# A change to a kernel

A Trainium2 kernel in Tile for eight cores. Each change is traced through the code before it is run; then its result is given, and at the end why.

## The inputs

From the reference program:

~~~python
kernel_name = 'mk_sandwich_d1_jaxref_r4_ddfb4d'
~~~

The reference program's inputs, by name, type and shape, before any split over the cores:

~~~text
L0_attn_hidden_states: bfloat16 [16, 512, 256]
L0_attn_ln_gamma: bfloat16 [256]
L0_attn_ln_beta: bfloat16 [256]
L0_attn_W_qkv: bfloat16 [768, 256]
L0_attn_b_qkv: bfloat16 [768]
L0_attn_W_out: bfloat16 [256, 256]
L0_attn_b_out: bfloat16 [256]
L0_ffn_router_kernel_DE: bfloat16 [256, 8]
L0_ffn_kernel_gating_EDF: bfloat16 [8, 256, 512]
L0_ffn_kernel_up_EDF: bfloat16 [8, 256, 512]
L0_ffn_kernel_down_EFD: bfloat16 [8, 512, 256]
~~~

## The kernel

This version passes the check below.

~~~python
from contextlib import ExitStack
import concourse.bass as bass
from concourse import mybir
from concourse.masks import make_identity
F = mybir.ActivationFunctionType
A = mybir.AluOpType
BF = mybir.dt.bfloat16
F32 = mybir.dt.float32
I32 = mybir.dt.int32
X = mybir.AxisListType.X
ET = mybir.EngineType
PSUM = bass.MemoryType.PSUM
EPS = 1e-5
SAFE = 310.0
def input_shard_spec():
    return {"L0_attn_hidden_states": (("core_a", "core_b", "hbm"), None, None)}
def rsqrt(nc, pool, v, n, name):
    sh = pool.tile([128, n], I32, name=name + "_sh")
    y = pool.tile([128, n], F32, name=name + "_y")
    t = pool.tile([128, n], F32, name=name + "_t")
    nc.vector.tensor_single_scalar(sh[:], v.bitcast(I32), 1, A.arith_shift_right)
    nc.vector.tensor_scalar(y[:].bitcast(I32), sh[:], -1.0, float(0x5F3759DF), A.mult, A.add)
    for _ in range(3):
        nc.vector.tensor_tensor(t[:], y[:], y[:], A.mult)
        nc.vector.scalar_tensor_tensor(t[:], t[:], -0.5, v, A.mult, A.mult)
        nc.vector.scalar_tensor_tensor(y[:], t[:], 1.5, y[:], A.add, A.mult)
    return y
def weave(streams):
    left = [[iter(s), n, 0] for s, n in streams]
    while left:
        one = min(left, key=lambda z: (z[2] + 1) / z[1])
        try:
            next(one[0])
            one[2] += 1
        except StopIteration:
            left.remove(one)
def kernel(tc, ins, outs):
    nc = tc.nc
    x_in = ins["L0_attn_hidden_states"]
    out = outs[0]
    with ExitStack() as es:
        cst = es.enter_context(tc.tile_pool(name="cst", bufs=1))
        wk = es.enter_context(tc.tile_pool(name="wk", bufs=2))
        pp = es.enter_context(tc.tile_pool(name="pp", bufs=1, space=PSUM))
        def ps(tag, bufs, shape, dt=F32):
            return pp.tile(shape, dt, tag=tag, bufs=bufs, name=tag)
        rot = lambda shape, dt=F32: ps("rot", 2, shape, dt)
        sbig = lambda shape, dt=F32: ps("s", 2, shape, dt)
        ctp = lambda shape, dt=F32: ps("ct", 1, shape, dt)
        yp = lambda shape, dt=F32: ps("y", 1, shape, dt)
        x = cst.tile([128, 8, 256], BF, name="x")
        xf = x_in.rearrange("b s h -> (b s) h").rearrange("(t p) h -> p t h", p=128)
        wq = cst.tile([128, 6, 256], BF, name="wq")
        wqv = ins["L0_attn_W_qkv"].rearrange("(t p) h -> p t h", p=128)
        nc.sync.dma_start(out=x[:, 0:4, :], in_=xf[:, 0:4, :])
        nc.scalar.dma_start(out=wq[:], in_=wqv)
        nc.sync.dma_start(out=x[:, 4:8, :], in_=xf[:, 4:8, :])
        wo = cst.tile([128, 2, 256], BF, name="wo")
        nc.scalar.dma_start(out=wo[:], in_=ins["L0_attn_W_out"].rearrange("(t p) h -> p t h", p=128))
        gb = cst.tile([128, 2, 2], BF, name="gb")
        bqp = cst.tile([128, 8], BF, name="bqp")
        bv = cst.tile([128, 2], BF, name="bv")
        rt = cst.tile([128, 2, 8], BF, name="rt")
        bo = cst.tile([1, 256], BF, name="bo")
        nc.vector.memset(bqp[:], 0.0)
        bqv = ins["L0_attn_b_qkv"]
        with nc.allow_non_contiguous_dma(reason="small vectors"):
            nc.gpsimd.dma_start(out=gb[:, 0, :], in_=ins["L0_attn_ln_gamma"].rearrange("(c p) -> p c", p=128))
            nc.gpsimd.dma_start(out=gb[:, 1, :], in_=ins["L0_attn_ln_beta"].rearrange("(c p) -> p c", p=128))
            for g in range(4):
                nc.gpsimd.dma_start(
                    out=bqp[32 * g : 32 * g + 16, :],
                    in_=bqv[0:512].rearrange("(t g d) -> g d t", g=4, d=16)[g],
                )
            nc.sync.dma_start(out=bv[:], in_=bqv[512:768].rearrange("(c p) -> p c", p=128))
            nc.sync.dma_start(out=rt[:], in_=ins["L0_ffn_router_kernel_DE"].rearrange("(c p) e -> p c e", p=128))
        nc.sync.dma_start(out=bo[:], in_=ins["L0_attn_b_out"][None, :])
        wg = cst.tile([128, 8, 2, 512], BF, name="wg")
        wu = cst.tile([128, 8, 2, 512], BF, name="wu")
        wd = cst.tile([128, 8, 4, 256], BF, name="wd")
        for e in range(8):
            nc.sync.dma_start(out=wg[:, e], in_=ins["L0_ffn_kernel_gating_EDF"][e].rearrange("(c p) f -> p c f", p=128))
            nc.sync.dma_start(out=wu[:, e], in_=ins["L0_ffn_kernel_up_EDF"][e].rearrange("(c p) f -> p c f", p=128))
            nc.sync.dma_start(out=wd[:, e], in_=ins["L0_ffn_kernel_down_EFD"][e].rearrange("(c p) f -> p c f", p=128))
        idb = cst.tile([128, 128], BF, name="idb")
        make_identity(nc, idb[:])
        idf = cst.tile([128, 128], F32, name="idf")
        make_identity(nc, idf[:])
        ones = cst.tile([1, 128], BF, name="ones")
        nc.gpsimd.memset(ones[:], 1.0)
        io = cst.tile([128, 1], I32, name="io")
        nc.gpsimd.iota(io[:], pattern=[[0, 1]], base=0, channel_multiplier=1)
        io2 = cst.tile([128, 1], I32, name="io2")
        nc.vector.tensor_single_scalar(io2[:], io[:], 31, A.bitwise_and)
        bko = cst.tile([128, 1], F32, name="bko")
        nc.vector.tensor_scalar(bko[:], io2[:], 16.0, None, A.is_equal)
        grp = cst.tile([128, 1], I32, name="grp")
        nc.vector.tensor_single_scalar(grp[:], io[:], 5, A.arith_shift_right)
        low = cst.tile([128, 1], F32, name="low")
        nc.vector.tensor_scalar(low[:], io2[:], 16.0, None, A.is_lt)
        sel = cst.tile([128, 32], BF, name="sel")
        nc.vector.memset(sel[:], 0.0)
        for g in range(4):
            nc.vector.tensor_scalar(sel[:, g : g + 1], grp[:], float(g), low[:, 0:1], A.is_equal, A.mult)
        gbf = cst.tile([128, 2, 2], F32, name="gbf")
        nc.vector.tensor_copy(gbf[:], gb[:])
        bqf = cst.tile([128, 8], F32, name="bqf")
        nc.vector.tensor_copy(bqf[:], bqp[:])
        rtf = cst.tile([128, 2, 8], F32, name="rtf")
        nc.vector.tensor_copy(rtf[:], rt[:])
        nc.vector.tensor_scalar(bqf[:, 4:8], bqf[:, 4:8], bko[:, 0:1], None, A.add)
        wT = cst.tile([128, 2, 8, 4, 32], BF, name="wT")
        nc.vector.memset(wT[:, :, :, :, 16:32], 0.0)
        wvT = cst.tile([128, 2, 256], BF, name="wvT")
        woT = cst.tile([128, 2, 256], BF, name="woT")
        QT = cst.tile([128, 4, 1024], BF, name="QT")
        KT = cst.tile([128, 4, 1024], BF, name="KT")
        va = cst.tile([128, 8, 16, 32], BF, name="va")
        nc.vector.memset(va[:, :, :, 17:32], 0.0)
        nc.vector.memset(va[:, :, :, 16:17], 1.0)
        for c in range(2):
            p = sbig([128, 6, 128], BF)
            for o in range(6):
                nc.tensor.transpose(p[:, o, :], wq[:, o, 128 * c : 128 * c + 128], idb[:])
            nc.scalar.activation(
                wT[:, c, :, :, 0:16],
                p[:, 0:4, :].rearrange("p o (t g s) -> p (o t) g s", g=4, s=16),
                F.Copy,
            )
            nc.scalar.activation(wvT[:, c, :].rearrange("p (o s) -> p o s", o=2), p[:, 4:6, :], F.Copy)
        st = cst.tile([128, 8, 6], F32, name="st")
        mv = cst.tile([128, 8, 2], F32, name="mv")
        xn = cst.tile([128, 8, 256], BF, name="xn")
        xa = cst.tile([128, 8, 256], F32, name="xa")
        xnT = cst.tile([128, 2, 1024], BF, name="xnT")
        btot = cst.tile([128, 256], F32, name="btot")
        flags = cst.tile([1, 2], I32, name="flags")
        def ln1(b):
            t0 = 4 * b
            for t in range(t0, t0 + 4):
                nc.vector.bn_stats(st[:, t, :], x[:, t, :])
                nc.vector.bn_aggr(mv[:, t, :], st[:, t, :])
            ve = cst.tile([128, 4], F32, name=f"ve{b}")
            nc.vector.tensor_scalar_add(ve[:], mv[:, t0 : t0 + 4, 1], EPS)
            r1 = rsqrt(nc, cst, ve[:], 4, f"r1{b}")
            v2 = cst.tile([128, 4], F32, name=f"v2{b}")
            nc.vector.tensor_tensor(v2[:], r1[:], r1[:], A.mult)
            nc.vector.tensor_tensor(v2[:], v2[:], mv[:, t0 : t0 + 4, 1], A.mult)
            nc.vector.tensor_scalar_add(v2[:], v2[:], EPS)
            r2 = rsqrt(nc, cst, v2[:], 4, f"r2{b}")
            r12 = cst.tile([128, 4], F32, name=f"r12{b}")
            nc.vector.tensor_tensor(r12[:], r1[:], r2[:], A.mult)
            for i in range(4):
                t = t0 + i
                nc.vector.tensor_scalar(xn[:, t, :], x[:, t, :], mv[:, t, 0:1], r12[:, i : i + 1], A.subtract, A.mult)
            return r1
        def xa_of(b, r1):
            for i in range(4):
                t = 4 * b + i
                nc.gpsimd.tensor_scalar(xa[:, t, :], x[:, t, :], mv[:, t, 0:1], r1[:, i : i + 1], A.subtract, A.mult)
                nc.gpsimd.tensor_tensor(xa[:, t, :], xa[:, t, :], btot[:], A.add)
        def qkv(b):
            sl = slice(512 * b, 512 * b + 512)
            for c in range(2):
                p = rot([128, 512], BF)
                for t in range(4):
                    nc.tensor.transpose(p[:, 128 * t : 128 * t + 128], xn[:, 4 * b + t, 128 * c : 128 * c + 128], idb[:])
                nc.scalar.activation(
                    xnT[:, c, sl], p[:], F.Identity, bias=gbf[:, 1, c : c + 1], scale=gbf[:, 0, c : c + 1]
                )
            yield
            nqk = ctp([128, 512]), yp([128, 512])
            for t in range(4):
                for k in range(2):
                    p = rot([128, 512])
                    for c in range(2):
                        nc.tensor.matmul(
                            p[:], wT[:, c, 4 * k + t].rearrange("p g s -> p (g s)"), xnT[:, c, sl], start=(c == 0), stop=(c == 1)
                        )
                    dst = (QT, KT)[k]
                    nc.scalar.activation(dst[:, t, sl], p[:], F.Identity, bias=bqf[:, 4 * k + t : 4 * k + t + 1])
                    sq = wk.tile([128, 512], BF, name="sq")
                    nc.vector.tensor_tensor(sq[:], dst[:, t, sl], dst[:, t, sl], A.mult)
                    nc.tensor.matmul(nqk[k][32 * t : 32 * t + 32, :], sel[:], sq[:], start=True, stop=True, tile_position=(0, 32 * t))
                    yield
            mm = wk.tile([128, 2], F32, name="mm")
            for k in range(2):
                nc.vector.tensor_reduce(mm[:, k : k + 1], nqk[k][:], X, A.max)
            nc.vector.tensor_tensor(mm[:, 0:1], mm[:, 0:1], mm[:, 1:2], A.mult)
            pm = rot([128, 128])
            nc.tensor.transpose(pm[0:1, :], mm[:, 0:1], idf[:])
            m1 = wk.tile([1, 1], F32, name="m1")
            nc.vector.tensor_reduce(m1[:], pm[0:1, :], X, A.max)
            nc.vector.tensor_scalar(flags[:, b : b + 1], m1[:], SAFE * SAFE, None, A.is_gt)
            yield
            for kp in range(2):
                p = rot([128, 2, 256])
                for j in range(2):
                    kt = 2 * kp + j
                    for c in range(2):
                        nc.tensor.matmul(
                            p[:, j, :], xnT[:, c, 512 * b + 128 * kt : 512 * b + 128 * kt + 128], wvT[:, c, :],
                            start=(c == 0), stop=(c == 1), skip_group_check=True,
                        )
                nc.scalar.activation(
                    va[:, 4 * b + 2 * kp : 4 * b + 2 * kp + 2, :, 0:16], p[:].rearrange("p j (h d) -> p j h d", d=16), F.Copy
                )
                yield
        def guard(b):
            sl = slice(512 * b, 512 * b + 512)
            unsafe = nc.values_load(flags[0:1, b : b + 1], engines=[ET.PE, ET.DVE], min_val=0, max_val=1)
            with tc.If(unsafe > 0):
                for qt in range(4):
                    q0 = 512 * b + 128 * qt
                    for t in range(4):
                        nm = wk.tile([128, 128], BF, name="nm")
                        nc.vector.memset(nm[:], 0.0)
                        for g in range(4):
                            p = rot([128, 512])
                            nc.tensor.matmul(
                                p[:], QT[32 * g : 32 * g + 16, t, q0 : q0 + 128], KT[32 * g : 32 * g + 16, t, sl], start=True, stop=True
                            )
                            nc.vector.tensor_reduce(nm[:, 32 * g + 16 : 32 * g + 17], p[:], X, A.max, negate=True)
                        pt = rot([128, 128], BF)
                        nc.tensor.transpose(pt[:], nm[:], idb[:])
                        nc.vector.tensor_tensor(QT[:, t, q0 : q0 + 128], QT[:, t, q0 : q0 + 128], pt[:], A.add)
        x1 = xa
        res = cst.tile([128, 8, 256], BF, name="res")
        st8 = {}
        def attn(i):
            b, q0 = i // 2, 256 * i
            cts = wk.tile([128, 4, 256], BF, name="cts")
            pend = []
            def av():
                ct, t, kp, pts = pend.pop(0)
                for j in range(2):
                    for g in range(4):
                        nc.tensor.matmul(
                            ct[32 * g : 32 * g + 32, t % 2, :],
                            va[:, 4 * b + 2 * kp + j, 4 * t + g, :],
                            pts[g // 2][:, g % 2, j, :],
                            start=(kp == 0 and j == 0 and t % 2 == 0),
                            stop=(kp == 1 and j == 1),
                            skip_group_check=True,
                            tile_position=(0, 32 * g),
                        )
                if t % 2 == 1 and kp == 1:
                    nc.scalar.activation(cts[:, t - 1 : t + 1, :], ct[:], F.Copy)
            ct = None
            for t in range(4):
                for kp in range(2):
                    pts = []
                    for gp in range(2):
                        s = sbig([128, 2, 2, 256])
                        for j in range(2):
                            k0 = 512 * b + 128 * (2 * kp + j)
                            for gg in range(2):
                                g = 2 * gp + gg
                                nc.tensor.matmul(
                                    s[:, gg, j, :], KT[32 * g : 32 * g + 32, t, k0 : k0 + 128],
                                    QT[32 * g : 32 * g + 32, t, q0 : q0 + 256], start=True, stop=True,
                                )
                        pt = wk.tile([128, 2, 2, 256], BF, name="pt", bufs=6)
                        nc.scalar.activation(pt[:], s[:], F.Exp, scale=0.25)
                        pts.append(pt)
                        if gp == 0 and pend:
                            av()
                        yield
                    if t % 2 == 0 and kp == 0:
                        ct = ctp([128, 2, 256])
                    pend.append((ct, t, kp, pts))
            av()
            st8[i] = cts
        def post(i):
            cts = st8.pop(i)
            ctx = wk.tile([128, 2, 16, 16], BF, name="ctx")
            p = rot([128, 2, 16, 32], BF)
            for q in range(2):
                for t in range(4):
                    nc.tensor.transpose(
                        p[:, q, 4 * t : 4 * t + 4, :].rearrange("p h d -> p (h d)"), cts[:, t, 128 * q : 128 * q + 128], idb[:]
                    )
            rc = wk.tile([128, 2, 16], F32, name="rc")
            nc.vector.reciprocal(rc[:], p[:, :, :, 16])
            nc.vector.tensor_tensor(ctx[:], p[:, :, :, 0:16], rc[:].unsqueeze(3).to_broadcast([128, 2, 16, 16]), A.mult)
            yield
            p = rot([128, 2, 2, 128], BF)
            for c in range(2):
                for q in range(2):
                    nc.tensor.transpose(p[:, c, q, :], ctx[:, q, 8 * c : 8 * c + 8, :].rearrange("p h d -> p (h d)"), idb[:])
            cT = wk.tile([128, 2, 2, 128], BF, name="cT")
            nc.vector.tensor_copy(cT[:], p[:])
            yield
            po = rot([128, 2, 256])
            for q in range(2):
                for c in range(2):
                    nc.tensor.matmul(po[:, q, :], cT[:, c, q, :], woT[:, c, :], start=(c == 0), stop=(c == 1), skip_group_check=True)
            tt_ = wk.tile([128, 2, 256], F32, name="tt_")
            nc.vector.tensor_tensor(tt_[:], po[:], xa[:, 2 * i : 2 * i + 2, :], A.add)
            yield
            def stats(src, nm):
                m = wk.tile([128, 2, 2], F32, name=nm + "m")
                s6 = wk.tile([128, 2, 6], F32, name=nm + "s")
                for q in range(2):
                    nc.vector.bn_stats(s6[:, q, :], src[:, q, :])
                    nc.vector.bn_aggr(m[:, q, :], s6[:, q, :])
                v = wk.tile([128, 2], F32, name=nm + "v")
                nc.vector.tensor_scalar_add(v[:], m[:, :, 1], EPS)
                return m, rsqrt(nc, wk, v[:], 2, nm + "r")
            st8["stats"] = stats
            m, r = stats(tt_, "la")
            for q in range(2):
                nc.vector.tensor_scalar(tt_[:, q, :], tt_[:, q, :], m[:, q, 0:1], r[:, q : q + 1], A.subtract, A.mult)
            x1b = x1[:, 2 * i : 2 * i + 2, :]
            nc.vector.tensor_tensor(x1b, tt_[:], x[:, 2 * i : 2 * i + 2, :], A.add)
            yield
            m, r = stats(x1b, "lb")
            xf2 = wk.tile([128, 2, 256], F32, name="xf2", bufs=1)
            for q in range(2):
                nc.vector.tensor_scalar(xf2[:, q, :], x1[:, 2 * i + q, :], m[:, q, 0:1], r[:, q : q + 1], A.subtract, A.mult)
            yield
            p = rot([128, 2, 256])
            for q in range(2):
                for c in range(2):
                    nc.tensor.transpose(p[:, c, 128 * q : 128 * q + 128], xf2[:, q, 128 * c : 128 * c + 128], idf[:])
            xTf = wk.tile([128, 2, 256], F32, name="xTf", bufs=1)
            nc.vector.tensor_copy(xTf[:], p[:])
            xT = wk.tile([128, 2, 256], BF, name="xT")
            nc.scalar.activation(xT[:], p[:], F.Copy)
            yield
            pl = rot([128, 2, 8])
            for q in range(2):
                for c in range(2):
                    nc.tensor.matmul(
                        pl[:, q, :], xTf[:, c, 128 * q : 128 * q + 128], rtf[:, c, :], start=(c == 0), stop=(c == 1), skip_group_check=True
                    )
            lg = wk.tile([128, 2, 8], F32, name="lg")
            nc.vector.tensor_copy(lg[:], pl[:])
            m8 = wk.tile([128, 2, 8], F32, name="m8")
            for q in range(2):
                nc.vector.max(m8[:, q, :], lg[:, q, :])
            yield
            ngl = wk.tile([128, 2, 8], F32, name="ngl")
            nc.vector.tensor_tensor(ngl[:], lg[:], m8[:, :, 0:1].to_broadcast([128, 2, 8]), A.subtract)
            ex = wk.tile([128, 2, 8], F32, name="ex")
            nc.scalar.activation(ex[:], ngl[:], F.Exp)
            dd = wk.tile([128, 2, 2], F32, name="dd")
            nc.vector.tensor_tensor(dd[:, :, 0], m8[:, :, 1], m8[:, :, 0], A.subtract)
            e2 = wk.tile([128, 2], F32, name="e2")
            nc.scalar.activation(e2[:], dd[:, :, 0], F.Exp)
            sm = wk.tile([128, 2], F32, name="sm")
            nc.vector.tensor_reduce(sm[:], ex[:], X, A.add)
            rs = wk.tile([128, 2], F32, name="rs")
            nc.vector.reciprocal(rs[:], sm[:])
            nc.vector.scalar_tensor_tensor(dd[:, :, 1], e2[:], 1.0, rs[:], A.subtract, A.mult)
            ed = wk.tile([128, 2], F32, name="ed")
            nc.scalar.activation(ed[:], dd[:, :, 1], F.Exp)
            yield
            w1 = wk.tile([128, 2, 1], F32, name="w1")
            nc.vector.tensor_scalar(w1[:, :, 0], ed[:], 1.0, 2.0, A.add, A.mult)
            nc.vector.reciprocal(w1[:], w1[:])
            w2 = wk.tile([128, 2, 1], F32, name="w2")
            nc.vector.tensor_scalar(w2[:], w1[:], -1.0, 0.5, A.mult, A.add)
            o1 = wk.tile([128, 2, 8], F32, name="o1")
            o2 = wk.tile([128, 2, 8], F32, name="o2")
            wts = wk.tile([128, 2, 8], BF, name="wts")
            bc = lambda a: a.to_broadcast([128, 2, 8])
            nc.vector.tensor_tensor(o1[:], lg[:], bc(m8[:, :, 0:1]), A.is_equal)
            nc.vector.tensor_tensor(o2[:], lg[:], bc(m8[:, :, 1:2]), A.is_equal)
            nc.vector.tensor_tensor(o1[:], o1[:], bc(w1[:]), A.mult)
            nc.vector.tensor_tensor(o2[:], o2[:], bc(w2[:]), A.mult)
            nc.vector.tensor_tensor(wts[:], o1[:], o2[:], A.add)
            yield
            wbc = wk.tile([128, 8, 256], BF, name="wbc", bufs=1)
            xw = wk.tile([128, 8, 2, 256], BF, name="xw", bufs=1)
            for e2_ in range(4):
                p = rot([128, 2, 256])
                for ee in range(2):
                    e = 2 * e2_ + ee
                    for q in range(2):
                        nc.tensor.matmul(
                            p[:, ee, 128 * q : 128 * q + 128], wts[:, q, e : e + 1].to_broadcast([128, 128]), idb[:], start=True, stop=True
                        )
                nc.scalar.activation(wbc[:, 2 * e2_ : 2 * e2_ + 2, :], p[:], F.Copy)
                for ee in range(2):
                    e = 2 * e2_ + ee
                    nc.gpsimd.tensor_tensor(xw[:, e], xT[:], wbc[:, e : e + 1, :].to_broadcast([128, 2, 256]), A.mult)
                yield
            st8[("f", i)] = (xT, xw)
        def ffn(i):
            xT, xw = st8.pop(("f", i))
            y = yp([128, 2, 256])
            for e in range(8):
                hh = wk.tile([128, 4, 256], BF, name="hh")
                for fp in range(2):
                    pg = rot([128, 2, 256])
                    pu = rot([128, 2, 256])
                    for w, src, p in ((wg, xT[:], pg), (wu, xw[:, e], pu)):
                        for ff in range(2):
                            f = 2 * fp + ff
                            for c in range(2):
                                nc.tensor.matmul(
                                    p[:, ff, :], w[:, e, c, 128 * f : 128 * f + 128], src[:, c, :],
                                    start=(c == 0), stop=(c == 1), skip_group_check=True,
                                )
                    th = wk.tile([128, 2, 256], BF, name="th")
                    nc.scalar.activation(th[:], pg[:], F.Tanh, scale=0.5)
                    a_ = wk.tile([128, 2, 256], BF, name="a_")
                    nc.vector.scalar_tensor_tensor(a_[:], th[:], 1.0, pg[:], A.add, A.mult)
                    nc.vector.tensor_tensor(hh[:, 2 * fp : 2 * fp + 2, :], a_[:], pu[:], A.mult)
                    yield
                for q in range(2):
                    for f in range(4):
                        nc.tensor.matmul(
                            y[:, q, :], hh[:, f, 128 * q : 128 * q + 128], wd[:, e, f, :],
                            start=(e == 0 and q == 0 and f == 0), stop=(e == 7 and f == 3), skip_group_check=True,
                        )
                yield
            m, r = st8["stats"](y, "lc")
            t_ = wk.tile([128, 2, 256], F32, name="yn", bufs=1)
            for q in range(2):
                nc.vector.tensor_scalar(t_[:, q, :], y[:, q, :], m[:, q, 0:1], r[:, q : q + 1], A.subtract, A.mult)
                nc.vector.tensor_tensor(res[:, 2 * i + q, :], t_[:, q, :], x1[:, 2 * i + q, :], A.add)
            yield
        def run(g):
            for _ in g:
                pass
        r1 = ln1(0)
        run(qkv(0))
        for c in range(2):
            p = rot([128, 2, 128], BF)
            for o in range(2):
                nc.tensor.transpose(p[:, o, :], wo[:, o, 128 * c : 128 * c + 128], idb[:])
            nc.vector.tensor_copy(woT[:, c, :].rearrange("p (o s) -> p o s", o=2), p[:])
        guard(0)
        def misc():
            r1b = ln1(1)
            yield
            pb = rot([128, 256])
            for c in range(2):
                nc.tensor.matmul(pb[0:1, :], bv[:, c : c + 1], woT[:, c, :], start=(c == 0), stop=False)
            nc.tensor.matmul(pb[0:1, :], ones[0:1, 0:1], bo[:], start=False, stop=True)
            bt = cst.tile([1, 256], F32, name="bt")
            nc.vector.tensor_copy(bt[:], pb[0:1, :])
            bhi = cst.tile([1, 256], BF, name="bhi")
            nc.vector.tensor_copy(bhi[:], bt[:])
            blo = cst.tile([1, 256], BF, name="blo")
            nc.vector.tensor_tensor(blo[:], bt[:], bhi[:], A.subtract)
            pb2 = rot([128, 256])
            nc.tensor.matmul(pb2[:], ones[:], bhi[:], start=True, stop=False)
            nc.tensor.matmul(pb2[:], ones[:], blo[:], start=False, stop=True)
            nc.vector.tensor_copy(btot[:], pb2[:])
            xa_of(0, r1)
            yield
            yield from qkv(1)
            xa_of(1, r1b)
        every = [cst.tile([128, 8, 512], BF, name=f"every{i}") for i in range(4)]
        of = out.rearrange("b s h -> (b s) h").rearrange("(r i t p) h -> i p r t h", p=128, t=2, i=4)
        def chain(*gs):
            for g in gs:
                yield from g
        with tc.collective(replica_groups=[list(range(8))], shared_outs=[t[:] for t in every], sems=4) as cc:
            incs = []
            def send(i):
                incs.append(
                    cc.remote_dma_broadcast_einops(
                        every[i][:], res[:, 2 * i : 2 * i + 2, :].rearrange("p t h -> p (t h)"),
                        remote_sem=cc.sems[i], repeat="R p f -> S p R f",
                    )
                )
            def recv(i):
                cc.wait_inc(cc.sems[i], incs[i], acquire=[every[i][:]])
                for t in range(2):
                    nc.sync.dma_start(
                        out=of[i, :, :, t, :], in_=every[i][:].rearrange("p r (t h) -> p r t h", h=256)[:, :, t, :]
                    )
            weave([(attn(0), 16), (misc(), 14)])
            run(post(0))
            weave([(attn(1), 16), (ffn(0), 25)])
            send(0)
            run(post(1))
            guard(1)
            weave([(attn(2), 16), (ffn(1), 25)])
            send(1)
            recv(0)
            run(post(2))
            weave([(attn(3), 16), (ffn(2), 25)])
            send(2)
            recv(1)
            run(post(3))
            run(ffn(3))
            send(3)
            recv(2)
            recv(3)
~~~

## The check

Each version is built for the chip and then run in the instruction-level simulator with its race detector on. The run must end, and the outputs must be finite and agree with the reference within bounds. A version can fail by a data race, a semaphore race, a deadlock, NaN or inf, wrong values, a read of memory that it has not written, or a refusal by the build. The simulator fills memory that was never written with NaN and refuses most reads of bytes that still belong to an earlier tile. Tile gives a tile its slot at its first write; tiles of one tag take their slots in the order in which the code first writes them, while other ready work may be reordered; a deadlock over slots is found when the kernel is built. The race detector takes semaphore waits and drains, with what follows from them, as order. Queue order serves between TensorE's matmuls and transposes, except in the row-tile case below; on another engine it does not order a compute instruction's write after an earlier compute instruction's read, whatever the distance. It also counts as data races, when nothing orders them, two engines on one PSUM bank and 32-partition quadrant, reads included; two matmuls from different row tiles of one tiling mode into one bank and quadrant; and two Pool instructions in which different Q7 cores both read or both write the same 16 partitions, the cores being counted from each operand's start partition. A wait on an engine's compute instruction covers its earlier compute instructions. Most reads of SBUF or PSUM bytes last written under another tensor's name are refused, padding included.

## Change 1, to the kernel above

~~~diff
--- before.py
+++ after.py
@@ -20,7 +20,7 @@
     t = pool.tile([128, n], F32, name=name + "_t")
     nc.vector.tensor_single_scalar(sh[:], v.bitcast(I32), 1, A.arith_shift_right)
     nc.vector.tensor_scalar(y[:].bitcast(I32), sh[:], -1.0, float(0x5F3759DF), A.mult, A.add)
-    for _ in range(3):
+    for _ in range(2):
         nc.vector.tensor_tensor(t[:], y[:], y[:], A.mult)
         nc.vector.scalar_tensor_tensor(t[:], t[:], -0.5, v, A.mult, A.mult)
         nc.vector.scalar_tensor_tensor(y[:], t[:], 1.5, y[:], A.add, A.mult)
@@ -44,8 +44,19 @@
         pp = es.enter_context(tc.tile_pool(name="pp", bufs=1, space=PSUM))
         def ps(tag, bufs, shape, dt=F32):
             return pp.tile(shape, dt, tag=tag, bufs=bufs, name=tag)
-        rot = lambda shape, dt=F32: ps("rot", 2, shape, dt)
-        sbig = lambda shape, dt=F32: ps("s", 2, shape, dt)
+        def rot(shape, dt=F32):
+            n = 1
+            for k in shape[1:]:
+                n *= k
+            w = 1024 if dt == F32 else 2048
+            whole = ps("s", 3, [128, w], dt)
+            t = whole[:, 0:n]
+            if len(shape) == 3:
+                t = t.rearrange("p (a b) -> p a b", a=shape[1])
+            elif len(shape) == 4:
+                t = t.rearrange("p (a b c) -> p a b c", a=shape[1], b=shape[2])
+            return t
+        sbig = rot
         ctp = lambda shape, dt=F32: ps("ct", 1, shape, dt)
         yp = lambda shape, dt=F32: ps("y", 1, shape, dt)
         x = cst.tile([128, 8, 256], BF, name="x")
@@ -55,8 +66,14 @@
         nc.sync.dma_start(out=x[:, 0:4, :], in_=xf[:, 0:4, :])
         nc.scalar.dma_start(out=wq[:], in_=wqv)
         nc.sync.dma_start(out=x[:, 4:8, :], in_=xf[:, 4:8, :])
-        wo = cst.tile([128, 2, 256], BF, name="wo")
-        nc.scalar.dma_start(out=wo[:], in_=ins["L0_attn_W_out"].rearrange("(t p) h -> p t h", p=128))
+        idb = cst.tile([128, 128], BF, name="idb")
+        make_identity(nc, idb[:])
+        io = cst.tile([128, 1], I32, name="io")
+        nc.gpsimd.iota(io[:], pattern=[[0, 1]], base=0, channel_multiplier=1)
+        idf = cst.tile([128, 128], F32, name="idf")
+        make_identity(nc, idf[:])
+        ones = cst.tile([1, 128], BF, name="ones")
+        nc.gpsimd.memset(ones[:], 1.0)
         gb = cst.tile([128, 2, 2], BF, name="gb")
         bqp = cst.tile([128, 8], BF, name="bqp")
         bv = cst.tile([128, 2], BF, name="bv")
@@ -65,16 +82,18 @@
         nc.vector.memset(bqp[:], 0.0)
         bqv = ins["L0_attn_b_qkv"]
         with nc.allow_non_contiguous_dma(reason="small vectors"):
-            nc.gpsimd.dma_start(out=gb[:, 0, :], in_=ins["L0_attn_ln_gamma"].rearrange("(c p) -> p c", p=128))
-            nc.gpsimd.dma_start(out=gb[:, 1, :], in_=ins["L0_attn_ln_beta"].rearrange("(c p) -> p c", p=128))
+            nc.scalar.dma_start(out=gb[:, 0, :], in_=ins["L0_attn_ln_gamma"].rearrange("(c p) -> p c", p=128))
+            nc.scalar.dma_start(out=gb[:, 1, :], in_=ins["L0_attn_ln_beta"].rearrange("(c p) -> p c", p=128))
             for g in range(4):
-                nc.gpsimd.dma_start(
+                nc.sync.dma_start(
                     out=bqp[32 * g : 32 * g + 16, :],
                     in_=bqv[0:512].rearrange("(t g d) -> g d t", g=4, d=16)[g],
                 )
-            nc.sync.dma_start(out=bv[:], in_=bqv[512:768].rearrange("(c p) -> p c", p=128))
-            nc.sync.dma_start(out=rt[:], in_=ins["L0_ffn_router_kernel_DE"].rearrange("(c p) e -> p c e", p=128))
-        nc.sync.dma_start(out=bo[:], in_=ins["L0_attn_b_out"][None, :])
+            nc.gpsimd.dma_start(out=bv[:], in_=bqv[512:768].rearrange("(c p) -> p c", p=128))
+            nc.gpsimd.dma_start(out=rt[:], in_=ins["L0_ffn_router_kernel_DE"].rearrange("(c p) e -> p c e", p=128))
+        nc.gpsimd.dma_start(out=bo[:], in_=ins["L0_attn_b_out"][None, :])
+        wo = cst.tile([128, 2, 256], BF, name="wo")
+        nc.sync.dma_start(out=wo[:], in_=ins["L0_attn_W_out"].rearrange("(t p) h -> p t h", p=128))
         wg = cst.tile([128, 8, 2, 512], BF, name="wg")
         wu = cst.tile([128, 8, 2, 512], BF, name="wu")
         wd = cst.tile([128, 8, 4, 256], BF, name="wd")
@@ -82,14 +101,6 @@
             nc.sync.dma_start(out=wg[:, e], in_=ins["L0_ffn_kernel_gating_EDF"][e].rearrange("(c p) f -> p c f", p=128))
             nc.sync.dma_start(out=wu[:, e], in_=ins["L0_ffn_kernel_up_EDF"][e].rearrange("(c p) f -> p c f", p=128))
             nc.sync.dma_start(out=wd[:, e], in_=ins["L0_ffn_kernel_down_EFD"][e].rearrange("(c p) f -> p c f", p=128))
-        idb = cst.tile([128, 128], BF, name="idb")
-        make_identity(nc, idb[:])
-        idf = cst.tile([128, 128], F32, name="idf")
-        make_identity(nc, idf[:])
-        ones = cst.tile([1, 128], BF, name="ones")
-        nc.gpsimd.memset(ones[:], 1.0)
-        io = cst.tile([128, 1], I32, name="io")
-        nc.gpsimd.iota(io[:], pattern=[[0, 1]], base=0, channel_multiplier=1)
         io2 = cst.tile([128, 1], I32, name="io2")
         nc.vector.tensor_single_scalar(io2[:], io[:], 31, A.bitwise_and)
         bko = cst.tile([128, 1], F32, name="bko")
@@ -103,12 +114,12 @@
         for g in range(4):
             nc.vector.tensor_scalar(sel[:, g : g + 1], grp[:], float(g), low[:, 0:1], A.is_equal, A.mult)
         gbf = cst.tile([128, 2, 2], F32, name="gbf")
-        nc.vector.tensor_copy(gbf[:], gb[:])
+        nc.gpsimd.tensor_copy(gbf[:], gb[:])
         bqf = cst.tile([128, 8], F32, name="bqf")
-        nc.vector.tensor_copy(bqf[:], bqp[:])
+        nc.gpsimd.tensor_copy(bqf[:], bqp[:])
         rtf = cst.tile([128, 2, 8], F32, name="rtf")
-        nc.vector.tensor_copy(rtf[:], rt[:])
-        nc.vector.tensor_scalar(bqf[:, 4:8], bqf[:, 4:8], bko[:, 0:1], None, A.add)
+        nc.gpsimd.tensor_copy(rtf[:], rt[:])
+        nc.gpsimd.tensor_scalar(bqf[:, 4:8], bqf[:, 4:8], bko[:, 0:1], None, A.add)
         wT = cst.tile([128, 2, 8, 4, 32], BF, name="wT")
         nc.vector.memset(wT[:, :, :, :, 16:32], 0.0)
         wvT = cst.tile([128, 2, 256], BF, name="wvT")
@@ -116,8 +127,8 @@
         QT = cst.tile([128, 4, 1024], BF, name="QT")
         KT = cst.tile([128, 4, 1024], BF, name="KT")
         va = cst.tile([128, 8, 16, 32], BF, name="va")
-        nc.vector.memset(va[:, :, :, 17:32], 0.0)
-        nc.vector.memset(va[:, :, :, 16:17], 1.0)
+        nc.gpsimd.memset(va[:, :, :, 17:32], 0.0)
+        nc.gpsimd.memset(va[:, :, :, 16:17], 1.0)
         for c in range(2):
             p = sbig([128, 6, 128], BF)
             for o in range(6):
@@ -141,20 +152,15 @@
                 nc.vector.bn_stats(st[:, t, :], x[:, t, :])
                 nc.vector.bn_aggr(mv[:, t, :], st[:, t, :])
             ve = cst.tile([128, 4], F32, name=f"ve{b}")
-            nc.vector.tensor_scalar_add(ve[:], mv[:, t0 : t0 + 4, 1], EPS)
-            r1 = rsqrt(nc, cst, ve[:], 4, f"r1{b}")
-            v2 = cst.tile([128, 4], F32, name=f"v2{b}")
-            nc.vector.tensor_tensor(v2[:], r1[:], r1[:], A.mult)
-            nc.vector.tensor_tensor(v2[:], v2[:], mv[:, t0 : t0 + 4, 1], A.mult)
-            nc.vector.tensor_scalar_add(v2[:], v2[:], EPS)
-            r2 = rsqrt(nc, cst, v2[:], 4, f"r2{b}")
-            r12 = cst.tile([128, 4], F32, name=f"r12{b}")
-            nc.vector.tensor_tensor(r12[:], r1[:], r2[:], A.mult)
+            nc.vector.tensor_scalar(ve[:], mv[:, t0 : t0 + 4, 1], 1.0 + EPS, EPS * EPS, A.mult, A.add)
+            r12 = rsqrt(nc, cst, ve[:], 4, f"r12{b}")
             for i in range(4):
                 t = t0 + i
                 nc.vector.tensor_scalar(xn[:, t, :], x[:, t, :], mv[:, t, 0:1], r12[:, i : i + 1], A.subtract, A.mult)
-            return r1
-        def xa_of(b, r1):
+        def xa_of(b):
+            v1 = cst.tile([128, 4], F32, name=f"v1{b}")
+            nc.vector.tensor_scalar_add(v1[:], mv[:, 4 * b : 4 * b + 4, 1], EPS)
+            r1 = rsqrt(nc, cst, v1[:], 4, f"r1{b}")
             for i in range(4):
                 t = 4 * b + i
                 nc.gpsimd.tensor_scalar(xa[:, t, :], x[:, t, :], mv[:, t, 0:1], r1[:, i : i + 1], A.subtract, A.mult)
@@ -177,10 +183,14 @@
                         nc.tensor.matmul(
                             p[:], wT[:, c, 4 * k + t].rearrange("p g s -> p (g s)"), xnT[:, c, sl], start=(c == 0), stop=(c == 1)
                         )
-                    dst = (QT, KT)[k]
-                    nc.scalar.activation(dst[:, t, sl], p[:], F.Identity, bias=bqf[:, 4 * k + t : 4 * k + t + 1])
                     sq = wk.tile([128, 512], BF, name="sq")
-                    nc.vector.tensor_tensor(sq[:], dst[:, t, sl], dst[:, t, sl], A.mult)
+                    bias = bqf[:, 4 * k + t : 4 * k + t + 1]
+                    if k == 0:
+                        nc.scalar.activation(QT[:, t, sl], p[:], F.Identity, bias=bias)
+                        nc.vector.tensor_tensor(sq[:], QT[:, t, sl], QT[:, t, sl], A.mult)
+                    else:
+                        nc.vector.tensor_scalar_add(KT[:, t, sl], p[:], bias)
+                        nc.scalar.activation(sq[:], p[:], F.Square, bias=bias)
                     nc.tensor.matmul(nqk[k][32 * t : 32 * t + 32, :], sel[:], sq[:], start=True, stop=True, tile_position=(0, 32 * t))
                     yield
             mm = wk.tile([128, 2], F32, name="mm")
@@ -260,7 +270,7 @@
                                     s[:, gg, j, :], KT[32 * g : 32 * g + 32, t, k0 : k0 + 128],
                                     QT[32 * g : 32 * g + 32, t, q0 : q0 + 256], start=True, stop=True,
                                 )
-                        pt = wk.tile([128, 2, 2, 256], BF, name="pt", bufs=6)
+                        pt = wk.tile([128, 2, 2, 256], BF, name="pt", bufs=5)
                         nc.scalar.activation(pt[:], s[:], F.Exp, scale=0.25)
                         pts.append(pt)
                         if gp == 0 and pend:
@@ -372,7 +382,7 @@
             nc.vector.tensor_tensor(wts[:], o1[:], o2[:], A.add)
             yield
             wbc = wk.tile([128, 8, 256], BF, name="wbc", bufs=1)
-            xw = wk.tile([128, 8, 2, 256], BF, name="xw", bufs=1)
+            xw = wk.tile([128, 8, 2, 256], BF, name="xw", bufs=2)
             for e2_ in range(4):
                 p = rot([128, 2, 256])
                 for ee in range(2):
@@ -393,8 +403,8 @@
             for e in range(8):
                 hh = wk.tile([128, 4, 256], BF, name="hh")
                 for fp in range(2):
-                    pg = rot([128, 2, 256])
-                    pu = rot([128, 2, 256])
+                    pgu = rot([128, 2, 2, 256])
+                    pg, pu = pgu[:, 0], pgu[:, 1]
                     for w, src, p in ((wg, xT[:], pg), (wu, xw[:, e], pu)):
                         for ff in range(2):
                             f = 2 * fp + ff
@@ -425,7 +435,7 @@
         def run(g):
             for _ in g:
                 pass
-        r1 = ln1(0)
+        ln1(0)
         run(qkv(0))
         for c in range(2):
             p = rot([128, 2, 128], BF)
@@ -434,7 +444,7 @@
             nc.vector.tensor_copy(woT[:, c, :].rearrange("p (o s) -> p o s", o=2), p[:])
         guard(0)
         def misc():
-            r1b = ln1(1)
+            ln1(1)
             yield
             pb = rot([128, 256])
             for c in range(2):
@@ -450,10 +460,10 @@
             nc.tensor.matmul(pb2[:], ones[:], bhi[:], start=True, stop=False)
             nc.tensor.matmul(pb2[:], ones[:], blo[:], start=False, stop=True)
             nc.vector.tensor_copy(btot[:], pb2[:])
-            xa_of(0, r1)
+            xa_of(0)
             yield
             yield from qkv(1)
-            xa_of(1, r1b)
+            xa_of(1)
         every = [cst.tile([128, 8, 512], BF, name=f"every{i}") for i in range(4)]
         of = out.rearrange("b s h -> (b s) h").rearrange("(r i t p) h -> i p r t h", p=128, t=2, i=4)
         def chain(*gs):
@@ -475,19 +485,19 @@
                         out=of[i, :, :, t, :], in_=every[i][:].rearrange("p r (t h) -> p r t h", h=256)[:, :, t, :]
                     )
             weave([(attn(0), 16), (misc(), 14)])
-            run(post(0))
-            weave([(attn(1), 16), (ffn(0), 25)])
+            guard(1)
+            weave([(attn(1), 16), (post(0), 16)])
+            weave([(attn(2), 16), (post(1), 16)])
+            weave([(attn(3), 16), (post(2), 16)])
+            run(post(3))
+            run(ffn(0))
             send(0)
-            run(post(1))
-            guard(1)
-            weave([(attn(2), 16), (ffn(1), 25)])
+            run(ffn(1))
             send(1)
             recv(0)
-            run(post(2))
-            weave([(attn(3), 16), (ffn(2), 25)])
+            run(ffn(2))
             send(2)
             recv(1)
-            run(post(3))
             run(ffn(3))
             send(3)
             recv(2)
~~~

### Trace

**1. The hunks in order.**
- `rsqrt`: 3 Newton rounds become 2.
- `rot` and `sbig` share tag `"s"`: 3 slots, `[128, 1024]` F32 or `[128, 2048]` BF, so 4 KiB each.
- Loads change queue and order; `idb`, `io`, `idf`, `ones` move up.
- `gbf`, `bqf`, `rtf` copies and two `va` memsets move to gpsimd.
- `ln1` uses one `rsqrt`; `xa_of` computes `r1` itself.
- `qkv`: the K half is evacuated by Vector, and its square by Scalar from PSUM.
- `pt` goes from 6 to 5 slots; `xw` from 1 to 2.
- `ffn`: `pg` and `pu` are halves of one tile `pgu`.
- Main order: every `attn` and `post` comes first, then `ffn(0..3)`; `send`/`recv` follow; `guard(1)` moves up.

**2. `rsqrt` and `ln1`.** The bit-trick start is off by about 3.4e-2. One round leaves about 1.8e-3, two about 5e-6, far below bf16 rounding. Is the merged formula the same function? With r1² = 1/(v+EPS), r1·r2 = 1/sqrt(v + EPS(v+EPS)) = 1/sqrt(v(1+EPS) + EPS²), which is `1.0 + EPS, EPS * EPS`. The algebra agrees. `xa_of` reads `mv`, written by `ln1(b)` earlier in the code for both b.

**3. PSUM space and views.** Tag `s` takes 3 × 4 KiB = 6 banks, `ct` one, `y` one: 8 of 8. Widest use: `[128, 2, 2, 256]` F32 is 1024 elements, exactly `whole`. `[128, 6, 128]` BF is 768 of 2048. For `pgu`, each `p[:, ff, :]` is 256 F32 (1 KiB), so `pg` is bank 0 and `pu` bank 1; no matmul crosses a bank. Tanh on `pg` and the Vector ops that read it are ordered through `th`.

**4. SBUF space, in bytes.** Large `cst` tiles: x 4096, wq 3072, wo 1024, wg/wu/wd 49152, wT 4096, wvT+woT 2048, QT+KT 16384, va 8192, xn 4096, xa 8192, xnT 4096, btot 1024, res 4096, every 32768, bt/bhi/blo 2048, bo 512, idb+idf 768: 145664. Small ones, padded to 32, come to about 1536.
`wk`: sq 2048, cts 4096, pt 10240, nm 512, ctx 2048, cT 2048, tt_ 4096, xf2 2048, xTf 2048, xT 2048, wbc 4096, xw 16384, hh 4096, th 2048, a_ 2048, yn 2048: 61952, plus small tiles, about 3008. The total is 212160. The Trainium skill's SBUF page gives 224 − 16 = about 208 KiB, 212992. It fits by several hundred bytes on the printed lines; scratch of `make_identity` or of the collective is not shown.

**5. Moved setup.** `gpsimd.tensor_copy(gbf…)` and its siblings touch SBUF only, so the ban on GpSimd and PSUM is not met. `bqp` is memset before its four DMAs, and `bko` is written by Vector before the Pool add. `idb` is built before its first transposes. Tile tracks each of these named tiles, so the engine changes carry their waits.

**6. `qkv` K half.** `nc.vector.tensor_scalar_add(KT[:, t, sl], p[:], bias)` and `F.Square` both read `p` on different engines. Could they meet in one bank? Read against read does collide in hardware, but the language's bank tracker serializes any same-bank pair of two engines within a tensor, which closes it. Values: Square of (p + bias) in fp32, rounded once into `sq`, only feeds the safety bound.

**7. `pt` with 5 slots.** In `attn`, `av()` runs after the first `pt` of the next pair is written: two pending plus one new is 3 live. After `av` the two are read. Five slots suffice within code order.

**8. New order of `post` and `ffn`: lifetimes.** `post(i)` ends with `st8[("f", i)] = (xT, xw)`, and `ffn(i)` pops it and reads both: `((wg, xT[:], pg), (wu, xw[:, e], pu))`. Now all four posts precede `ffn(0)`.
- `xT = wk.tile(…, name="xT")`: pool default, 2 slots.
- `xw`: `bufs=2`.
- `wbc`: `bufs=1`.

Post 0 puts xT0 and xw0 in slot 0; post 1 puts xT1 and xw1 in slot 1. Neither slot is released until its last reader, in `ffn(0)` and `ffn(1)`, has run.

**9. Trip `post(2)`.** `nc.scalar.activation(xT[:], p[:], F.Copy)` is the first write of xT2. Both slots are taken; slot 0 is freed by the `wg` matmuls of `ffn(0)`. So this write waits, and its source `p`, one of 3 `s` slots, stays held. Routing in `post(2)` goes on from `xTf`, and `wbc` for trip 2 can be filled, but `xw[:, e]` reads xT2 and also needs a third `xw` slot. It waits too, so `wbc` of trip 2 is not released.

**10. Can `ffn(0)` be pulled ahead to free the slot?** Its inputs xT0 and xw0 are ready. It first writes `y` (free after `qkv(1)`) and `pgu`, which has tag `s`. Tiles of one tag are first written in code order, so `pgu` of `ffn(0)` comes after every `s` tile of `attn(3)`, of the rest of `post(2)` and of `post(3)`. The question becomes whether those can all pass with xT2 blocked.

**11. Trip `post(3)`.** With one `s` slot held by trip 2's `p`, `attn(3)` and the head of `post(3)` still rotate through the other two. Then xT3's source `p` is held as well: xT3 comes after xT2 in its tag. That is 2 of 3 slots. The last loop then runs: at `e2_ = 0`, `p` takes the third slot, and `activation(wbc[:, …], p[:], F.Copy)` needs `wbc`'s only slot, which is held until trip 2's `xw` multiplies have read it. Those wait on xT2. Now all 3 `s` slots are held; `e2_ = 1` cannot write its `p`, and `pgu` lies behind it.
The cycle: xT2 waits for `ffn(0)`'s matmuls, they wait for `pgu`, `pgu` waits for `post(3)`'s `s` tiles, and those wait for `wbc` and hence xT2. No ready work is left that frees any of these. Even with xT set aside, xw2 on two slots gives the same ring through `wbc`.

**12. Remaining places.** `guard(1)` runs before `attn(2)` and after `misc` wrote `flags[1]`. `cts` has 2 slots, and each `post(i)` is woven with `attn(i+1)`, so that tag rotates. Each `send(i)` follows `ffn(i)`, so `res` is written; semaphores are one per i, as before.

**13. Weighing.** The SBUF total is tight but fits on the printed lines. Arithmetic, banks and new operands close. The slot cycle of steps 9 to 11 depends on no timing: two `xT` and two `xw` slots cannot carry four posts to `ffn(0)`. The forecast is a deadlock over slots, found when the kernel is built.

Verdict before the run: it deadlocks (chance of passing: 3 in 100).

### Result

The version deadlocked.

~~~text
concourse.bass_interp.DeadlockException: Deadlock detected!
Tile xT_2078 (needed by I-2079, InstActivation from kernel.py::339) is waiting for a slot of tag 'xT' (without tag= or offset=, a tile's tag is its name) of pool 'wk' (bufs=2); all of that tag's slots are held by xT_1412, xT_1745.
Tile s_2401 (needed by I-2402, InstMatmult from kernel.py::391) is waiting for a slot of tag 's' (without tag= or offset=, a tile's tag is its name) of pool 'pp' (bufs=3); all of that tag's slots are held by s_2071, s_2344, s_2393.
Tile wbc_2391 (needed by I-2398, InstActivation from kernel.py::394) is waiting for a slot of tag 'wbc' (without tag= or offset=, a tile's tag is its name) of pool 'wk' (bufs=1); all of that tag's slots are held by wbc_2163.
If the tiles on a line above must be live at the same time, raise bufs= for their tag or give some of them another tag.
Core 0, ins I-2171, InstTensorTensor from kernel.py::397 deadlocked waiting for instruction I-2079, InstActivation from kernel.py::339 to complete in instruction I-2171
Core 0, ins I-2172, InstTensorTensor from kernel.py::397 deadlocked waiting for instruction I-2079, InstActivation from kernel.py::339 to complete in instruction I-2172
Core 0, ins I-2352, InstActivation from kernel.py::339 deadlocked waiting for instruction I-2079, InstActivation from kernel.py::339 to start in instruction I-2352
Core 0, ins I-2399, InstTensorTensor from kernels/tile_ow
~~~

## Trying a fix

Steps 9 to 11 found this: xT_2078 waits because xT_1412 and xT_1745 hold both slots; wbc_2391 waits behind wbc_2163, and s_2401 finds three slots held. A repair must place `ffn(0)` before `post(2)` and `ffn(1)` before `post(3)`; step 4 leaves no room for more `xw` slots.

~~~diff
--- before.py
+++ after.py
@@ -489,11 +489,11 @@
             weave([(attn(1), 16), (post(0), 16)])
             weave([(attn(2), 16), (post(1), 16)])
-            weave([(attn(3), 16), (post(2), 16)])
-            run(post(3))
             run(ffn(0))
             send(0)
+            weave([(attn(3), 16), (post(2), 16)])
             run(ffn(1))
             send(1)
             recv(0)
+            run(post(3))
             run(ffn(2))
             send(2)
~~~

At most two trips now lie between `post` and `ffn`, matching two `xT` and two `xw` slots; `wbc` is released by the multiplies of its own trip. Space totals stay as in step 4, with several hundred bytes left on the printed lines. The main remaining risk is a fault that the deadlock hid, in the merged PSUM tag. The collective keeps one semaphore per trip and its send and receive order, so passing is likely. Chance of passing: 80 in 100.

The patched version passed the check.

The run confirms that the order cures the ring; the patched version was not run on a chip. "A repair must place `ffn(0)` before `post(2)`" is too strong: building `wbc` and `xw` inside `ffn` from pending `xT` and `wts`, with four slots for each of those two and one for `xw` to stay within the space, is another place to mend. The patch gives up part of the change's order: `attn(3)` and `post(2)` no longer precede `ffn(0)`, nor `post(3)` `ffn(1)`.

## Why change 1 failed

The rule, one tag's tiles being first written in code order, is part of the check's statement: a consumer that needs a slot of a tag cannot pass that tag's earlier, blocked tiles. The first kernel had the same two `xT` slots and a single `xw`; running `ffn(i)` before `post(i + 1)` protected it.

On a chip. The build stops while the instructions are being ordered, so no program exists and nothing reaches a chip.

The trace in hindsight. Steps 8 to 11 reached the three blocked tiles that the message prints, of the tags `xT`, `s` and `wbc`; that `pgu` of `ffn(0)` lies behind them follows from the code, as the message does not print it. Step 12 has one false statement: "each `post(i)` is woven with `attn(i+1)`". Posts 0 to 2 are; the last is `run(post(3))` alone. Nothing rests on it. The sum of step 4 recounts to 212160 bytes and several hundred to spare; the patched version keeps every tile and passes, so the unseen scratch fits too. The second ring of step 11, "xw2 on two slots", was not run by itself. The patched version does not have it, since `ffn(0)` reads the first `xw` before `post(2)` writes the third.

To carry over. When a change moves all producers ahead of their consumers, count how many tiles of each tag are pending at the first consumer and compare with `bufs`. If too few, check whether that consumer needs a slot of a tag whose earlier tiles are themselves blocked.
